# A change to a kernel

A Trainium2 kernel in raw Bass. Each change is traced through the code before it is run; then its result is given, and at the end why.

## The inputs

From the reference program:

~~~python
kernel_name = 'mk_gnn_resnorm_d1_gnn_r32_ce6c53'
~~~

The reference program's inputs, by name, type and shape:

~~~text
x: float32 [3125, 128]
src: int32 [53125]
dst: int32 [53125]
edge_attr_64: float32 [53125, 64]
L0_gnn_u: float32 [1, 4]
L0_gnn_W1: float32 [192, 128]
L0_gnn_b1: float32 [128]
L0_gnn_g1: float32 [128]
L0_gnn_be1: float32 [128]
L0_gnn_W2: float32 [256, 256]
L0_gnn_b2: float32 [256]
L0_gnn_g2: float32 [256]
L0_gnn_be2: float32 [256]
L0_gnn_Wl: float32 [256, 128]
L0_gnn_bl: float32 [128]
~~~

## The kernel

This version passes the check below. Parts that the changes do not touch are left out, as marked.

~~~python
from contextlib import ExitStack
import concourse.bass as bass
from concourse import mybir
F32 = mybir.dt.float32
BF16 = mybir.dt.bfloat16
I32 = mybir.dt.int32
ALU = mybir.AluOpType
ACT = mybir.ActivationFunctionType
AX_X = mybir.AxisListType.X
P = 128
EPS = 1e-5
TINY = 1e-20
TILES = 4
GROUP = TILES * P
U = 4
KEEP = 3
WIN = 64
BEYOND = 64
WIDE = 256
PE_FROM, PE_TO = 1, 19
PE_TILES = 2
PORTIONS = [(0, 7), (7, 14), (14, 21), (21, 25)]
def gnn_kernel(nc, x, src, dst, ea, W1, b1, g1, be1, W2, b2, g2, be2, Wl, bl, out):
    N, F = x.shape
    E, FE = ea.shape
    H2 = W2.shape[1] // P
    NT = 25
    PN = N // NT
    NG = (E + GROUP - 1) // GROUP
    NI = NG // U
    assert F == P and FE * 2 == P and NT * PN == N and NG == NI * U and H2 == 2
    LAST = E - (NG - 1) * GROUP
    LP = LAST // TILES
    LR = LAST - LP * TILES
    PAD = N
    YROWS = 25 * P
    NB = (N + WIDE) // WIDE
    NAGG = NB * WIDE
    assert NAGG >= N + WIN and NI % 2 == 0
    CH = 4 * PN
    CHUNKS = [(c, min(CH, N - c)) for c in range(0, N, CH)]
    NC = len(CHUNKS)
    DVE_MEAN = 2
    DVE_RELU = 6
    BATCH = [(t, min(4, NT - t)) for t in range(0, NT, 4)]
    DVE_NORM = [int(3 <= b < len(BATCH) - 1) for b in range(len(BATCH))]
    POOL_Z = list(range(1, len(BATCH) - 1))
    XLOADS = [BATCH[0:1], BATCH[1:2], BATCH[2:4], BATCH[4:]]
    YSAVES = [BATCH[0:2], BATCH[2:4], BATCH[4:6], BATCH[6:]]
    ytab = nc.dram_tensor("ytab", (YROWS, F), F32, kind="Internal").ap()
    h2x_dram = nc.dram_tensor("h2x_dram", (NT, P, H2 * PN), F32, kind="Internal").ap()
    spill = nc.dram_tensor("spill", (NI, P, TILES * F), F32, kind="Internal").ap()
    rc_dram = nc.dram_tensor("rc_dram", (N,), F32, kind="Internal").ap()
    hot_dram = nc.dram_tensor("hot_dram", (NI, P, U * TILES * WIN), BF16, kind="Internal").ap()
    ctx = ExitStack()
    with ctx:
        def sb(name, shape, dt=F32):
            return ctx.enter_context(nc.sbuf_tensor(name, shape, dt))
        def pb(name, shape):
            return ctx.enter_context(nc.psum_tensor(name, shape, F32))
        def sem(name):
            return ctx.enter_context(nc.semaphore(name))
        GF = TILES * F
# ... lines 64 to 70 left out
        ear = work2[:, 0:2, :]
        eat = work2[:, 2:4, :]
# ... lines 73 to 75 left out
        agg = sb("agg", [P, NAGG])
        cnt = sb("cnt", [P, NAGG])
# ... lines 78 to 80 left out
        ident = sb("ident", [P, P])
        w1x = sb("w1x", [P, F])
        w1e = sb("w1e", [P, 2, F])
# ... lines 84 to 91 left out
        RCN = NI // 2 - 5
        XTP = NT // RCN
        CUTS = [(0, PN // 16 * 16), (PN // 16 * 16, PN)]
        ROWS = [(0, (NG - 1) // 16 * 16), ((NG - 1) // 16 * 16, NG - 1)]
        NODEIN = 16 * ((H2 + len(CUTS)) * (RCN + 1) + 3 + 3 * H2)
        TAB = 16 * (len(CUTS) * len(YSAVES) + 1)
# ... lines 98 to 102 left out
        def tail(n):
            nonlocal at
            at -= n
            return res[:, at:at + n]
# ... lines 107 to 123 left out
        def head(n):
            nonlocal near
            near += n
            return res[:, near - n:near]
# ... lines 128 to 140 left out
        mv3 = head(NT * 2)
        rs3 = head(NT)
        nm3 = head(NT)
        colh = head(16)
        mv2 = head(2 * H2)
        assert H2 * N + NT * F + (H2 + H2 + 1) * P <= 9 * KEEP * GF and near <= (NI - 3) * KEEP * GF
        w2x = agg[:, 0:H2 * P]
        h2x = agg[:, H2 * P:H2 * P + H2 * PN]
        hot012 = agg[:, GF:GF + 21 * PE_TILES * P // 2].bitcast(BF16).rearrange("p (t e) -> p t e", t=21)
        assert H2 * P + H2 * PN <= GF and PORTIONS[-1] == (21, NT) and len(PORTIONS) == U
        def node_hot(t):
            return hot012[0:PN, t, :] if t < 21 else hot3[0:PN, t - 21, :]
        assert NT == NI - 1 and all((i + 1) * KEEP * GF <= NI * KEEP * GF - N + i * PN for i in range(NT))
        psT = [pb(f"psT{i}", [P, 512]) for i in range(2)]
        psH = [pb(f"psH{i}", [P, GF]) for i in range(2)]
        psC = [pb(f"psC{i}", [P, GF]) for i in range(2)]
        psS = pb("psS", [P, 512])
        psX = pb("psX", [P, 512])
        psA = [psH[0], psH[1], psC[0], psC[1]]
        psG = psC[1][:, 0:PE_TILES * F]
        negu = psX[:, 0:F].unsqueeze(1).broadcast_to([P, TILES, F])
        BANK = [psT[0], psT[1], psS] + psA
        s_x = [sem(f"x_loaded{k}") for k in range(len(XLOADS))]
        s_w1x = sem("w1x_loaded")
        s_w = sem("w_loaded")
# ... lines 166 to 173 left out
        s_rowt = sem("rows_turned")
        s_idx = sem("indices_ready")
        s_yhi = sem("y_high_part")
        s_ylow = sem("y_low_parts")
# ... lines 178 to 183 left out
        s_xt = sem("xt_ready")
        s_yps = sem("y_psum")
        s_ysb = sem("y_ready")
        s_zr = sem("zeros_ready")
        s_tab = sem("table_written")
        x_out = sem("w2_x_copied")
        x_saved = sem("w2_x_saved")
        ea_loaded = [sem(f"ea_loaded{i}") for i in range(2)]
        ea_turned = sem("ea_turned")
        eat_ready = sem("eat_ready")
        prod_ready = sem("ea_product_ready")
        gathered = [sem(f"gathered{i}") for i in range(U)]
        h_ready = sem("h_ready")
        sq_ready = sem("sq_ready")
        h_summed = sem("h_summed")
        sq_summed = sem("sq_summed")
        s_folded = sem("sums_folded")
        spilled = sem("spilled")
        hotb_ready = sem("hotb_ready")
        cnt_ps = sem("cnt_psum_ready")
        cnt_added = sem("cnt_added")
        s_set = sem("memory_preset")
        s_bn1 = sem("bn1_chain")
        s_sqrt1 = sem("bn1_sqrt")
        s_uin = sem("diag_u_ready")
# ... lines 209 to 261 left out
        def c(i, n=1):
            return col[:, i:i + n]
        def resg(i, q):
            return res[:, bass.ds((i * KEEP + q) * GF, GF)]
        def slot(i, q):
            return resg(i, q) if q < KEEP else away
        def sq_fold(k):
            return sq[:, 0, k * F:(k + 1) * F]
        def tiles(g):
            return g.rearrange("p (j f) -> p j f", j=TILES)
        def gathers_in(i, taken):
            if taken:
                return 16 * (TILES - PE_TILES) * (i + 1) + 16 * PE_TILES * PE_FROM
            if isinstance(i, int) and i < PE_FROM:
                return 16 * TILES * (i + 1)
            return 16 * TILES * (i + 1) - 16 * PE_TILES * (PE_TO - PE_FROM)
        def first(i, q, back_by):
            return isinstance(i, int) and U * i + q < back_by
        def normalise(act, b, zv, zov):
            t0, n = BATCH[b]
            act.wait_ge(s_ln, b + 1)
            for t in range(t0, t0 + n - DVE_NORM[b]):
                act.activation(zov[:, t, :], zv[:, t, :], ACT.Identity, bias=nm3[0:PN, t:t + 1],
                               scale=rs3[0:PN, t:t + 1]).then_inc(s_zo, 1)
        def counts_out(q):
            q.dma_start(cntc[0:PN, :], cnt[0:1, 0:N]).then_inc(s_cc, 16)
        def counts_to_dram(q):
            q.wait_ge(s_rc, 2)
            q.dma_start(rc_dram.rearrange("(p t) -> p t", t=NT), cntc[0:PN, :]).then_inc(s_rcd, 16)
        def counts_back(q):
            q.wait_ge(s_rcd, 16)
            for part in range(2):
                cut = slice(part * NAGG // 2, min(N, (part + 1) * NAGG // 2))
                q.dma_start(cnt[:, cut], rc_dram[cut].partition_broadcast(P)).then_inc(s_rcb, 16)
        def invert_counts(dve):
            dve.wait_ge(s_cc, 16)
            dve.tensor_scalar(cntc[0:PN, :], cntc[0:PN, :], 1.0, None, ALU.max).then_inc(s_rc, 1)
            dve.wait_ge(s_rc, 1)
            dve.reciprocal(cntc[0:PN, :], cntc[0:PN, :]).then_inc(s_rc, 1)
        def general(dve, resg):
# ... lines 302 to 310 left out
            dve.tensor_tensor(loc[:, :, :], loc[:, :, :],
                              psT[0][:, 0:NG].unsqueeze(1).broadcast_to([P, TILES, NG]), ALU.add).then_inc(g_iota, 1)
            with dve.Fori(0, NI) as i:
                for q in range(U):
# ... lines 315 to 321 left out
                    with dve.Fori(0, NB) as b:
# ... lines 323 to 327 left out
                        dve.wait_ge(g_hot, NB * g + b + 1)
                        dve.tensor_scalar(now, now, float(WIDE), None, ALU.add).then_inc(g_iota, 1)
                        dve.wait_ge(g_summed, NB * g + b + 1)
                        a = agg[:, bass.ds(b * WIDE, WIDE)]
                        n = cnt[:, bass.ds(b * WIDE, WIDE)]
                        dve.tensor_tensor(a, a, psH[0][:, 0:WIDE], ALU.add)
                        dve.tensor_tensor(n, n, psH[1][:, 0:WIDE], ALU.add).then_inc(g_added, 1)
                        dve.wait_ge(g_added, NB * g + b + 1)
            none = res[:, NI * KEEP * GF - NAGG:NI * KEEP * GF]
            dve.tensor_scalar(none, cnt[:, :], 0.0, None, ALU.is_equal).then_inc(g_added, 1)
            dve.wait_ge(g_added, NB * NG + 1)
            dve.sem_inc(s_masked, 1)
# ... lines 340 to 346 left out
        def _(sp):
# ... lines 348 to 353 left out
            sp.wait_ge(s_w, 1)
            sp.dma_start(w1e[0:FE, 0, :], W1[F:F + FE, :]).then_inc(s_cols, 16)
            sp.dma_start(w1e[FE:P, 1, :], W1[F:F + FE, :]).then_inc(s_cols, 16)
            sp.dma_start(w2x, W2[0:F, :]).then_inc(s_cols, 16)
            for k, v in ((C_G, g1), (C_BE, be1), (C_B1, b1)):
                sp.dma_start(c(k), v.rearrange("(p a) -> p a", a=1)).then_inc(s_cols, 16)
            sp.wait_ge(s_zr, 1)
            sp.dma_start(ytab[N:YROWS, :], zeros[0:YROWS - N, :]).then_inc(s_tab, 16)
            def load_ea(i, q):
                if not first(i, q, 2):
                    sp.wait_ge(ea_turned, U * i + q - 1)
                s = ea_loaded[q % 2]
                sp.dma_start(ear[:, q % 2, :],
                             ea[bass.ds((i * U + q) * GROUP, GROUP), :].rearrange(
                                 "(p j) f -> p (j f)", j=TILES)).then_inc(s, 16)
# ... lines 369 to 373 left out
            for part in YSAVES:
# ... lines 375 to 377 left out
                for a, b in CUTS:
                    sp.dma_start(yv[a:b, t:t + n, :], ysv[a:b, t:t + n, :]).then_inc(s_tab, 16)
            def load_src(i):
                if not (isinstance(i, int) and i == PE_FROM):
                    sp.wait_ge(src_down, i - PE_FROM)
                    sp.sem_inc(slot_passed, 1)
                sp.dma_start(srcb, src[bass.ds((i * U + U - 1) * GROUP, GROUP)].partition_broadcast(P)
                             ).then_inc(src_loaded, 16)
# ... lines 386 to 400 left out
            for q in range(U - 1):
                load_ea(NI - 1, q)
            sp.wait_ge(ea_turned, NG - 2)
            sp.wait_ge(s_tab, TAB)
            e0 = (NG - 1) * GROUP
            s = ea_loaded[1]
# ... lines 407 to 421 left out
            def load_hot(i, par):
                sp.dma_start((hotb, hotb2)[par][:, :, :].rearrange("p q w -> p (q w)"),
                             hot_dram[bass.ds(i, 1), :, :].rearrange("a p w -> (a p) w")
                             ).then_inc(hot_back[par], 16)
            def load_back(i):
                sp.wait_ge(m_ready, U * i + 1)
                sp.sem_inc(slot_passed, 1)
                sp.wait_ge(reload, 16 * (i + 1))
                sp.sem_inc(slot_passed, 1)
                sp.dma_start(resg(i, 0), spill[bass.ds(i + 1, 1), :, :].rearrange("a p f -> (a p) f")
                             ).then_inc(reload, 16)
            h2v = h2.rearrange("p (h t c) -> p h t c", h=H2, t=NT)
            xnv2 = xn[0:PN, :].rearrange("p (t f) -> p t f", t=NT)
            def load_nodes(k, half):
                for h in range(H2 if half == 0 else 0):
                    sp.dma_start(h2v[:, h, bass.ds(k * XTP, XTP), :],
                                 h2x_dram[bass.ds(k * XTP, XTP), :, h * PN:(h + 1) * PN].rearrange("t p c -> p t c")
                                 ).then_inc(s_nodein, 16)
                if half == 1:
                    for a, b in CUTS:
                        sp.dma_start(xnv2[a:b, bass.ds(k * XTP, XTP), :],
                                     x[bass.ds(k * XTP * PN, XTP * PN), :].rearrange("(t p) f -> p t f", p=PN)[a:b]
                                     ).then_inc(s_nodein, 16)
            def load_rest():
                for h in range(H2):
                    sp.dma_start(h2v[:, h, RCN * XTP:NT, :],
                                 h2x_dram[RCN * XTP:NT, :, h * PN:(h + 1) * PN].rearrange("t p c -> p t c")
                                 ).then_inc(s_nodein, 16)
                for a, b in CUTS:
                    sp.dma_start(xnv2[a:b, RCN * XTP:NT, :],
                                 x[RCN * XTP * PN:N, :].rearrange("(t p) f -> p t f", p=PN)[a:b]).then_inc(s_nodein, 16)
            def load_weights():
                sp.dma_start(w2, W2[F:2 * F, :]).then_inc(s_nodein, 16)
                sp.dma_start(wl.rearrange("p (k c) -> p k c", k=H2), Wl.rearrange("(k p) c -> p k c", k=H2)
                             ).then_inc(s_nodein, 16)
                sp.dma_start(blr[0:PN, :], bl.partition_broadcast(PN)).then_inc(s_nodein, 16)
# ... lines 458 to 464 left out
                def load_step(i, par):
                    sp.wait_ge(hotf_ready, U * (i - 1))
                    sp.sem_inc(slot_passed, 1)
                    load_hot(i, par)
                    load_back(i - 1)
# ... lines 470 to 510 left out
        def _(pool):
            pool.memset(srow.bitcast(I32), PAD)
            pool.memset(drow.bitcast(I32), PAD).then_inc(s_rowset, 1)
            pool.memset(ident[:, :], 0.0).then_inc(s_pool, 1)
            pool.wait_ge(s_pool, 1)
            pool.affine_select(out=ident[:, :], in_=ident[:, :], compare_op=ALU.not_equal, fill=1.0, base=0,
                               pattern=[[-1, P]], channel_multiplier=1).then_inc(s_ident, 1)
            pool.memset(zeros, 0.0).then_inc(s_zr, 1)
            pool.iota(iota[:, :], [[1, WIN]], base=0, channel_multiplier=0,
                      allow_small_or_imprecise_dtypes=True)
            pool.memset(onesb[:, :], 1.0)
            pool.memset(ones[:, :], 1.0)
            pool.memset(epsc[:, :], EPS)
            pool.iota(down, [[0, 1]], base=0, channel_multiplier=-NT, allow_small_or_imprecise_dtypes=True)
            pool.memset(cnt[:, :], 0.0)
            pool.drain().then_inc(s_set, 1)
            pool.wait_ge(s_tab, TAB)
            pool.wait_ge(s_idx, 1)
            def gather(i, q):
                g = U * i + q
                if g >= U:
                    pool.wait_ge(h_ready, g - U + 1)
                if q == KEEP and i:
                    pool.wait_ge(spilled, 16 * i)
                    pool.wait_ge(sq_ready, g - U + 1)
                    pool.wait_ge(h_summed, g - U + 1)
                if i == NI - 1 and q == 0:
                    pool.wait_ge(cnt_ps, NT)
                rows = res[:, (i * KEEP + q) * GF:(i * KEEP + q + 1) * GF] if q < KEEP else away
                for j in range(TILES - PE_TILES if q == U - 1 and PE_FROM <= i < PE_TO else TILES):
                    pool.indirect_dma_start(
                        rows[:, j * F:(j + 1) * F], None, ytab,
                        bass.IndirectOffsetOnAxis(ap=srci[:, j, g:g + 1], axis=0)
                    ).then_inc(gathered[q], 16)
            for i in range(NI):
                for q in range(U):
                    gather(i, q)
            def add_window(i, q):
                g = U * i + q
                base = nc.values_load(basei[0:1, bass.ds(g, 1)], engines=(mybir.EngineType.Pool,), min_val=0,
                                      max_val=N, skip_runtime_bounds_check_because="dst holds node numbers")
                pool.wait_ge(wsum_ready, g + 1)
                if not first(i, q, 1):
                    pool.wait_ge(agg_added, g)
                w = agg[:, bass.ds(base, WIN)]
                pool.tensor_tensor(w, w, wsum[:, q, :], ALU.add).then_inc(agg_added, 1)
            wide = pool.value_load(rowi[0:1, 0:1], min_val=0, max_val=N)
            pool.wait_ge(agg_set, 2)
            pool.tensor_scalar(agg[:, :], agg[:, :], c(C_U), -1.0, ALU.mult, ALU.mult).then_inc(agg_set, 1)
            pool.wait_ge(agg_set, 3)
            with pool.If(wide < WIN):
# ... lines 562 to 575 left out
            pool.wait_ge(s_nodein, NODEIN)
            pool.tensor_scalar(nbl[0:PN, :], blr[0:PN, :], -1.0, None, ALU.mult).then_inc(s_bl, 1)
            for t in range(NT):
                rows = xn[0:PN, t * F:(t + 1) * F]
# ... lines 580 to 588 left out
        def _(pe):
            pe.wait_ge(s_ident, 1)
            def turn_lists():
                pe.wait_ge(s_rowf, 2)
                for k, r in enumerate((srowf, drowf)):
                    rv = r[0:NG, :].rearrange("g (p j) -> g j p", j=TILES)
                    for j in range(TILES):
                        last = pe.transpose((psS, psX)[k][:, j * NG:(j + 1) * NG], rv[:, j, :], ident[0:NG, 0:NG])
                    last.then_inc(s_rowt, 1)
                pe.transpose(psT[0][0:1, 0:NG], rowst[0:NG, 0:1], ident[0:NG, 0:NG])
                pe.transpose(psT[1][0:1, 0:NG], rowst[0:NG, 2:3], ident[0:NG, 0:NG]).then_inc(s_rowt, 1)
            xv = xn0[0:PN, :].rearrange("p (t f) -> p t f", t=NT)
            xtv = xt0.rearrange("f (p t) -> f t p", t=NT)
            def turn_x(b):
                t0, n = BATCH[b]
                pe.wait_ge(s_x[next(k for k, part in enumerate(XLOADS) if BATCH[b] in part)], 16 * len(CUTS))
                if b >= 2:
                    pe.wait_ge(s_xt, b - 1)
                for t in range(n):
                    last = pe.transpose(psC[b % 2][:, t * PN:(t + 1) * PN], xv[:, t0 + t, :], ident[0:PN, 0:PN])
                last.then_inc(s_xps, 1)
            LISTS = len(BATCH) - 1
            turn_x(0)
            for b, (t0, n) in enumerate(BATCH):
# ... lines 613 to 624 left out
                last.then_inc(s_yps, 1)
            pe.wait_ge(s_idx, 1)
            pe.wait_ge(s_set, 1)
            pe.wait_ge(s_wsgn, 2)
            def take_rows(i, q):
                n = U * (i - PE_FROM) + q
                if q == 0:
                    pe.wait_ge(rows_out, i - PE_FROM + 1)
                pe.wait_ge(nodes_hot, n + 1)
                for t in range(*PORTIONS[q]):
                    for a in range(PE_TILES):
                        for k in range(3):
                            last = pe.matmul(psG[:, a * F:(a + 1) * F], node_hot(t)[:, a * P:(a + 1) * P],
                                             ypart[0:PN, k, t, :], start=(t == 0 and a == 0 and k == 0), stop=False)
                last.then_inc(nodes_used, 1)
            def product(i, q, taking):
                g = U * i + q
                onto_rows = taking and q == U - 1
                pe.wait_ge(ea_loaded[q % 2], 16 * (2 * i + q // 2 + 1) if not (isinstance(i, int) and g == NG - 1)
                           else 16 * (2 * i + q // 2 + 4))
                if not first(i, q, 2):
                    pe.wait_ge(eat_ready, g - 1)
                for b in range(2):
                    last = pe.transpose(psT[q % 2][:, b * P:(b + 1) * P], ear[:, q % 2, b * P:(b + 1) * P], ident[:, :])
                last.then_inc(ea_turned, 1)
                if onto_rows:
                    take_rows(i, q)
                pe.wait_ge(eat_ready, g + 1)
                if not first(i, q, 2):
                    pe.wait_ge(h_ready, g - 1)
                for b in range(2):
                    last = pe.matmul(psG if onto_rows and b else psH[q % 2][:, b * 2 * F:(b + 1) * 2 * F],
                                     eat[:, q % 2, b * P:(b + 1) * P], w1e[:, :, :].rearrange("p a f -> p (a f)"),
                                     start=not (onto_rows and b), stop=True)
                last.then_inc(prod_ready, 1)
            def counts(i):
                turned_out = not (isinstance(i, int) and i == NI - 1)
                pe.wait_ge(hotb_ready, U * (i + 1))
                if not (isinstance(i, int) and i == 0):
                    pe.wait_ge(cnt_added, U * i)
                for q in range(U):
                    for j in range(TILES):
                        last = pe.matmul(psC[0][:, q * WIN:(q + 1) * WIN], onesb[:, :], hotb[:, q, j * WIN:(j + 1) * WIN],
                                  start=(j == 0), stop=(j == TILES - 1))
                for h in range(H2 if turned_out else 0):
                    last = pe.matmul(psC[0][:, U * WIN + h * PN:U * WIN + (h + 1) * PN], w2x[:, h * P:(h + 1) * P],
                              xt0[:, bass.ds(i * PN, PN)], start=True, stop=True)
                last.then_inc(cnt_ps, 1)
            def edge_step(i, taking):
                for q in range(U):
                    product(i, q, taking)
                    if taking and q < U - 1:
                        take_rows(i, q)
                counts(i)
            pe.sem_inc(nodes_used, U)
            edge_step(0, False)
            pe.wait_ge(s_ylow, 2)
            with pe.Fori(PE_FROM, PE_TO) as i:
                edge_step(i, True)
            with pe.Fori(PE_TO, NI - 1) as i:
                edge_step(i, False)
            edge_step(NI - 1, False)
            for k in range(2):
                pe.wait_ge(s_folded, k + 1)
                last = pe.matmul(psT[0][:, k:k + 1], sq_fold(k), ones[:, :], start=True, stop=True)
            last.then_inc(s_folded, 1)
            pe.wait_ge(s_uin, 1)
            pe.matmul(psX[:, 0:F], work[:, 3, F:2 * F], work[:, 3, 0:F], start=True, stop=True).then_inc(s_ups, 1)
            wide = pe.value_load(rowi[0:1, 0:1], min_val=0, max_val=N)
            def window_sum(i, q):
                g = U * i + q
                pe.wait_ge(m_ready, g + 1)
                pe.wait_ge(hotf_ready, g + 1)
                if not first(i, q, 4):
                    pe.wait_ge(wsum_ready, g - 3)
                for j in range(TILES):
                    n = min(WIN + BEYOND, (TILES - j) * WIN)
                    last = pe.matmul(psA[q][:, 0:n], mx[:, q, j * F:(j + 1) * F], hotf[:, q, j * WIN:j * WIN + n],
                                     start=(j == 0), stop=(j == TILES - 1))
                last.then_inc(summed, 1)
# ... lines 705 to 711 left out
            with pe.Else():
                pe.wait_ge(g_base, 1)
                pe.matmul(psT[0][:, 0:NG], work[0:1, 3, F:2 * F], work[0:1, 2, 0:NG], start=True,
                          stop=True).then_inc(g_base, 1)
                with pe.Fori(0, NG) as g:
                    with pe.Fori(0, NB) as b:
# ... lines 718 to 732 left out
            for k, (n, h) in enumerate(prods):
                c0, cw = CHUNKS[n]
                if n < DVE_MEAN:
                    pe.wait_ge(s_mean, n + 1)
                else:
                    pe.wait_ge(s_meanp, n + 1 - DVE_MEAN)
                if k >= len(BANK):
                    pe.wait_ge(s_h2, k - len(BANK) + 1)
                pe.matmul(BANK[k % len(BANK)][:, 0:cw], w2[:, h * P:(h + 1) * P], agg[:, c0:c0 + cw], start=True,
                          stop=True).then_inc(s_h2ps, 1)
            pe.wait_ge(s_h2, len(prods))
            for b, (t0, n) in enumerate(BATCH):
                pe.wait_ge(s_h2r, b + 1 if b < DVE_RELU else H2 * (b + 1) - DVE_RELU)
                pe.wait_ge(s_h2rd, min(b + 1, DVE_RELU))
                if b >= 4:
                    pe.wait_ge(s_relu, b - 3)
                for t in range(n):
                    o = BANK[b % 4][0:PN, t * F:(t + 1) * F]
                    for h in range(H2):
                        n0 = h * N + (t0 + t) * PN
                        last = pe.matmul(o, h2r[:, n0:n0 + PN], wl[:, h * F:(h + 1) * F], start=(h == 0),
                                         stop=(h == H2 - 1))
                last.then_inc(s_ops, 1)
        @block.scalar
        def _(act):
            act.dma_start(w1x[:, :], W1[0:F, :]).then_inc(s_w1x, 16)
            act.dma_start(gbc, g1.partition_broadcast(P)).then_inc(s_w1x, 16)
            act.wait_ge(s_rowset, 1)
            for r, d in ((srow, src), (drow, dst)):
                for a, b in ROWS:
                    act.dma_start(r[a:b, :].bitcast(I32),
                                  d[a * GROUP:b * GROUP].rearrange("(g e) -> g e", e=GROUP)).then_inc(s_rows, 16)
                act.dma_start(r[NG - 1:NG, 0:LAST].bitcast(I32),
                              d[(NG - 1) * GROUP:E].rearrange("(g e) -> g e", g=1)).then_inc(s_rows, 16)
            for b, (t, n) in enumerate(BATCH):
                act.wait_ge(s_yps, b + 1)
                act.activation(ysb[0:PN, t * F:(t + n) * F], psH[b % 2][0:PN, 0:n * F], ACT.Copy).then_inc(s_ysb, 1)
            act.wait_ge(s_ysb, len(BATCH))
            act.activation(ypart[0:PN, 0, :, :].rearrange("p t f -> p (t f)"), ysb[0:PN, :], ACT.Copy
                           ).then_inc(s_yhi, 1)
            def turned(i, q):
                g = U * i + q
                act.wait_ge(ea_turned, g + 1)
                if not first(i, q, 2):
                    act.wait_ge(prod_ready, g - 1)
                act.activation(eat[:, q % 2, :], psT[q % 2][:, 0:2 * P], ACT.Copy).then_inc(eat_ready, 1)
            def squares(i, q):
                g = U * i + q
                act.wait_ge(h_ready, g + 1)
                if q == KEEP:
                    act.dma_start(spill[bass.ds(i, 1), :, :].rearrange("a p f -> (a p) f"), away).then_inc(spilled, 16)
                elif q == KEEP - 1:
                    act.wait_ge(hotb_ready, U * i + U)
                    act.dma_start(hot_dram[bass.ds(i, 1), :, :].rearrange("a p w -> (a p) w"),
                                  hotb[:, :, :].rearrange("p q w -> p (q w)")).then_inc(hot_saved, 16)
                if not first(i, q, 2):
                    act.wait_ge(sq_summed, g - 1)
                act.activation(sq[:, q % 2, :], slot(i, q), ACT.Square).then_inc(sq_ready, 1)
            def x_product_out(i):
                act.wait_ge(cnt_ps, i + 1)
                if not (isinstance(i, int) and i == 0):
                    act.wait_ge(x_saved, 16 * i)
                act.activation(h2x, psC[0][:, U * WIN:U * WIN + H2 * PN], ACT.Copy).then_inc(x_out, 1)
                act.wait_ge(x_out, i + 1)
                act.dma_start(h2x_dram[bass.ds(i, 1), :, :].rearrange("a p c -> (a p) c"), h2x).then_inc(x_saved, 16)
            def less_partition(i):
                act.wait_ge(src_loaded, 16 * (i - PE_FROM + 1))
                if not (isinstance(i, int) and i == PE_FROM):
                    act.wait_ge(nodes_hot, U * (i - PE_FROM))
                act.activation(srcd.rearrange("p (j e) -> p j e", j=PE_TILES),
                               srcb.rearrange("p (e j) -> p j e", j=TILES)[:, TILES - PE_TILES:TILES, :],
                               ACT.Identity, bias=down).then_inc(src_down, 1)
            def rows_taken(i):
                act.wait_ge(prod_ready, U * (i + 1))
                act.wait_ge(spilled, 16 * i)
                act.wait_ge(h_summed, U * i)
                act.activation(away[:, GF - PE_TILES * F:GF], psG, ACT.Copy).then_inc(rows_out, 1)
            def edge_step(i, taken, spread):
                for q in range(U):
                    if taken and q == U - 1:
                        rows_taken(i)
                    if q < U - 1:
                        turned(i, q + 1)
                    elif not (isinstance(i, int) and i == NI - 1):
                        turned(i + 1, 0)
                    if q == 0 and not (isinstance(i, int) and i == 0):
                        x_product_out(i - 1)
                    if isinstance(i, int) and U * i + q == 0:
                        act.wait_ge(s_ylow, 1)
                        act.activation(ypart[0:PN, 1, :, :].rearrange("p t f -> p (t f)"), xn0[0:PN, :], ACT.Copy
                                       ).then_inc(s_yhi, 1)
                    squares(i, q)
                    if q == 1 and spread:
                        less_partition(i + 1)
            act.wait_ge(s_idx, 1)
            turned(0, 0)
            act.sem_inc(rows_out, 1)
            edge_step(0, False, True)
            act.wait_ge(s_tab, TAB)
            with act.Fori(PE_FROM, PE_TO - 1) as i:
                edge_step(i, True, True)
            edge_step(PE_TO - 1, True, False)
            with act.Fori(PE_TO, NI - 1) as i:
                edge_step(i, False, False)
            edge_step(NI - 1, False, False)
            act.wait_ge(s_bn1, 4)
            act.activation(c(C_SD), c(C_V), ACT.Sqrt).then_inc(s_sqrt1, 1)
            wide = act.value_load(rowi[0:1, 0:1], min_val=0, max_val=N)
            def hot_rows(i, q, par, uses):
                g = U * i + q
                if q == 0:
                    act.wait_ge(hot_back[par], 16 * uses)
                if not first(i, q, 4):
                    act.wait_ge(summed, g - 3)
                act.activation(hotf[:, q, :], (hotb, hotb2)[par][:, q, :], ACT.Copy).then_inc(hotf_ready, 1)
            def window_out(i, q):
                g = U * i + q
                act.wait_ge(summed, g + 1)
                if not first(i, q, 4):
                    act.wait_ge(agg_added, g - 3)
                act.activation(wsum[:, q, :], psA[q][:, 0:WIN], ACT.Copy).then_inc(wsum_ready, 1)
            def spread_step(i, par, uses):
                for q in range(U):
                    hot_rows(i, q, par, uses)
                    if q >= 2:
                        window_out(i, q - 2)
                    elif not (isinstance(i, int) and i == 0):
                        window_out(i - 1, q + 2)
            act.wait_ge(prod_ready, NG)
            with act.If(wide < WIN):
                for par in range(2):
# ... lines 864 to 884 left out
            def relu(n):
                c0, cw = CHUNKS[n]
                for h in range(H2 if n >= DVE_RELU else 1):
                    act.activation(h2r[:, h * N + c0:h * N + c0 + cw], h2[:, h * N + c0:h * N + c0 + cw], ACT.Relu,
                                   bias=colh[:, 12 + h:13 + h], scale=colh[:, 10 + h:11 + h]).then_inc(s_h2r, 1)
# ... lines 890 to 894 left out
                               ).then_inc(s_sqrt3, 1)
                if b >= 1:
                    normalise(act, b - 1, zv, zov)
            normalise(act, len(BATCH) - 1, zv, zov)
        @block.vector
        def _(dve):
            chain = [0]
            def link(ins):
                chain[0] += 1
                ins.then_inc(s_dv, 1)
                dve.wait_ge(s_dv, chain[0])
            dve.memset(w1e[:, :, :], 0.0).then_inc(s_w, 1)
            dve.wait_ge(s_w1x, 32)
            link(dve.tensor_scalar(sgn, gbc, 0.0, 2.0, ALU.is_ge, ALU.mult))
            link(dve.tensor_scalar(sgn, sgn, -1.0, None, ALU.add))
            dve.tensor_tensor(w1x[:, :], w1x[:, :], sgn, ALU.mult).then_inc(s_wsgn, 1)
            xtv = xt0.rearrange("f (p t) -> f t p", t=NT)
            def turned_x(b):
                t0, n = BATCH[b]
                dve.wait_ge(s_xps, b + 1)
                dve.tensor_copy(xtv[:, t0:t0 + n, :], psC[b % 2][:, 0:n * PN].rearrange("f (t p) -> f t p", t=n)
                                ).then_inc(s_xt, 1)
            turned_x(0)
            turned_x(1)
            dve.wait_ge(s_rows, 96)
            dve.tensor_copy(srowf[0:NG, :], srow[0:NG, :].bitcast(I32))
            link(dve.tensor_copy(drowf[0:NG, :], drow[0:NG, :].bitcast(I32)))
            turned_x(2)
            dve.tensor_reduce(rowst[0:NG, 0:1], drowf[0:NG, :], AX_X, ALU.min)
            turned_x(3)
            link(dve.tensor_reduce(rowst[0:NG, 1:2], drowf[0:NG, :], AX_X, ALU.max))
            turned_x(4)
            dve.tensor_scalar(drowf[0:NG, :], drowf[0:NG, :], rowst[0:NG, 0:1], None, ALU.subtract).then_inc(s_rowf, 1)
            dve.tensor_tensor(rowst[0:NG, 2:3], rowst[0:NG, 1:2], rowst[0:NG, 0:1], ALU.subtract).then_inc(s_rowf, 1)
            for b in range(5, len(BATCH)):
# ... lines 930 to 939 left out
            link(dve.tensor_copy(basei[0:1, :], psT[0][0:1, 0:NG]))
            dve.memset(col[:, C_M:C_M + 1], 0.0).then_inc(s_idx, 1)
            def onehot_b(i, q):
                g = U * i + q
                if q == 0 and not (isinstance(i, int) and i == 0):
                    dve.wait_ge(cnt_ps, i)
                    dve.wait_ge(hot_saved, 16 * i)
                dve.tensor_tensor(hotb[:, q, :].rearrange("p (j w) -> p j w", j=TILES),
                                  iota[:, :].unsqueeze(1).broadcast_to([P, TILES, WIN]),
                                  loc[:, :, bass.ds(g, 1)].broadcast_to([P, TILES, WIN]), ALU.is_equal).then_inc(hotb_ready, 1)
            def add_counts(i):
                dve.wait_ge(cnt_ps, i + 1)
                if not (isinstance(i, int) and i == NI - 1):
                    dve.wait_ge(x_out, i + 1)
                for q in range(U):
                    g = U * i + q
                    base = dve.value_load(basei[0:1, bass.ds(g, 1)], min_val=0, max_val=N)
                    if not first(i, q, 1):
                        dve.wait_ge(cnt_added, g)
                    w = cnt[:, bass.ds(base, WIN)]
                    dve.tensor_tensor(w, w, psC[0][:, q * WIN:(q + 1) * WIN], ALU.add).then_inc(cnt_added, 1)
            def make_h(i, q, taken):
                g = U * i + q
                n = (TILES - PE_TILES if taken and q == U - 1 else TILES) * F
                dve.wait_ge(prod_ready, g + 1)
                dve.wait_ge(gathered[q], gathers_in(i, taken) if q == U - 1 else 64 * (i + 1))
                if n < GF:
                    dve.wait_ge(rows_out, i - PE_FROM + 2)
                dve.tensor_tensor(slot(i, q)[:, 0:n], psH[q % 2][:, 0:n], slot(i, q)[:, 0:n], ALU.add
                                  ).then_inc(h_ready, 1)
            def node_onehots(i, q):
                n = U * (i - PE_FROM) + q
                if q == 0:
                    dve.wait_ge(src_down, i - PE_FROM + 1)
                dve.wait_ge(nodes_used, n + 1)
                for t in range(*PORTIONS[q]):
                    last = dve.tensor_scalar(node_hot(t), srcd[0:PN, :], float(t), None, ALU.is_equal)
                last.then_inc(nodes_hot, 1)
            def sum_h(i, q):
                g = U * i + q
                dve.wait_ge(h_ready, g + 1)
                if not first(i, q, 1):
                    dve.wait_ge(h_summed, g)
                dve.tensor_tensor(psS[:, :], slot(i, q), psS[:, :], ALU.add).then_inc(h_summed, 1)
            def sum_sq(i, q):
                g = U * i + q
                dve.wait_ge(sq_ready, g + 1)
                if not first(i, q, 1):
                    dve.wait_ge(sq_summed, g)
                dve.tensor_tensor(psX[:, :], sq[:, q % 2, :], psX[:, :], ALU.add).then_inc(sq_summed, 1)
            def fold(k, ps):
                dve.tensor_reduce(sq_fold(k), ps[:, :].rearrange("p (j f) -> p f j", j=TILES), AX_X, ALU.add
                                  ).then_inc(s_folded, 1)
            def low_part(k):
                dve.wait_ge(s_yhi, k + 1)
                dve.tensor_tensor((xn0[0:PN, :], ypart[0:PN, 2, :, :].rearrange("p t f -> p (t f)"))[k],
                                  (ysb, xn0)[k][0:PN, :], ypart[0:PN, k, :, :].rearrange("p t f -> p (t f)"),
                                  ALU.subtract).then_inc(s_ylow, 1)
            def edge_step(i, taken, taking_on):
                for q in range(U):
                    make_h(i, q, taken)
                    if isinstance(i, int) and U * i + q == 0:
                        low_part(1)
                    if taken and q < 2:
                        node_onehots(i, q + 2)
                    elif taking_on and q >= 2:
                        node_onehots(i + 1, q - 2)
                    if q < U - 1:
                        onehot_b(i, q + 1)
                    elif not (isinstance(i, int) and i == NI - 1):
                        onehot_b(i + 1, 0)
                    sum_h(i, q)
                    if q == 1 and not (isinstance(i, int) and i == 0):
                        add_counts(i - 1)
                    if isinstance(i, int) and U * i + q == NG - 1:
                        dve.wait_ge(h_summed, NG)
                        dve.wait_ge(sq_summed, NG - 1)
                        fold(0, psS)
                    sum_sq(i, q)
                if isinstance(i, int) and i == NI - 1:
                    add_counts(i)
            dve.wait_ge(s_set, 1)
            dve.wait_ge(s_idx, 1)
            link(dve.tensor_scalar(c(C_AG), c(C_G), 0.0, 2.0, ALU.is_ge, ALU.mult))
            link(dve.tensor_scalar(c(C_AG), c(C_AG), -1.0, None, ALU.add))
            link(dve.tensor_tensor(c(C_B1), c(C_B1), c(C_AG), ALU.mult))
            link(dve.tensor_tensor(c(C_AG), c(C_G), c(C_AG), ALU.mult))
# ... lines 1027 to 1040 left out
            def mark_edgeless(half):
                if half == 0:
                    dve.wait_ge(x_saved, 16 * NT)
                cut = slice(half * NAGG // 2, (half + 1) * NAGG // 2)
                dve.tensor_scalar(agg[:, cut], cnt[:, cut], 0.0, None, ALU.is_equal).then_inc(agg_set, 1)
            dve.wait_ge(cnt_added, NG)
            dve.wait_ge(sq_summed, NG)
            fold(1, psX)
            mark_edgeless(0)
            def bn(ins):
                bnc[0] += 1
                ins.then_inc(s_bn1, 1)
                dve.wait_ge(s_bn1, bnc[0])
# ... lines 1054 to 1071 left out
            def maxes(i, q):
                g = U * i + q
                if not first(i, q, 4):
                    dve.wait_ge(summed, g - 3)
                if q < KEEP:
                    hin = resg(i, q)
                else:
                    dve.wait_ge(reload, 16 * (i + 1))
                    hin = back if isinstance(i, int) and i == 0 else resg(i - 1, 0)
                dve.tensor_tensor(tiles(mx[:, q, :]), tiles(hin), negu, ALU.max).then_inc(m_ready, 1)
            def sum_step(i):
                for q in range(U):
                    maxes(i, q)
# ... lines 1085 to 1093 left out
            dve.wait_ge(s_nodein, NODEIN)
            dve.tensor_scalar(w2, w2, c(C_S), None, ALU.mult).then_inc(s_w2s, 1)
            dve.wait_ge(sums_over, 1)
            dve.wait_ge(s_rcb, 32)
# ... lines 1098 to 1118 left out
            def b2n(ins):
                bn2[0] += 1
                ins.then_inc(s_bn2, 1)
                dve.wait_ge(s_bn2, bn2[0])
# ... lines 1123 to 1136 left out
            for k in range(DVE_RELU + 1):
                for part, n in ((0, k), (1, k - 1)):
# ... lines 1139 to 1145 left out
                    else:
                        dve.wait_ge(s_h2n, n + 1)
                        dve.tensor_scalar(h2r[:, N + c0:N + c0 + cw], hc, 0.0, None, ALU.max).then_inc(s_h2rd, 1)
            zv = z[0:PN, :].rearrange("p (t f) -> p t f", t=NT)
            b3 = bs3[0:PN, :].rearrange("p (t s) -> p t s", s=6)
            m3 = mv3[0:PN, :].rearrange("p (t s) -> p t s", s=2)
            def out_max(b):
                t0, n = BATCH[b]
                dve.wait_ge(s_ops, b + 1)
                dve.tensor_tensor(zv[:, t0:t0 + n, :],
                                  BANK[b % 4][0:PN, 0:n * F].rearrange("p (t f) -> p t f", t=n),
                                  nbl[0:PN, :].unsqueeze(1).broadcast_to([PN, n, F]), ALU.max).then_inc(s_relu, 1)
                if b not in POOL_Z:
                    zb = z[0:PN, t0 * F:(t0 + n) * F]
                    dve.wait_ge(s_relu, b + 1)
                    dve.tensor_tensor(zb, zb, xn[0:PN, t0 * F:(t0 + n) * F], ALU.add).then_inc(s_zd, 1)
            def row_stats(b):
                t0, n = BATCH[b]
                if b in POOL_Z:
                    dve.wait_ge(s_z, POOL_Z.index(b) + 1)
                else:
                    dve.wait_ge(s_zd, b + 1 - sum(k < b for k in POOL_Z))
                for t in range(t0, t0 + n):
                    ins = dve.bn_stats(b3[:, t, :], zv[:, t, :])
                ins.then_inc(s_rst, 1)
            def join_stats(b):
                t0, n = BATCH[b]
                dve.wait_ge(s_rst, b + 1)
                for t in range(t0, t0 + n):
                    ins = dve.bn_aggr(m3[:, t, :], b3[:, t, :])
                ins.then_inc(s_rag, 1)
            def rstd(b):
                t0, n = BATCH[b]
                dve.wait_ge(s_sqrt3, b + 1)
                dve.reciprocal(rs3[0:PN, t0:t0 + n], rs3[0:PN, t0:t0 + n]).then_inc(s_rs, 1)
            def shift(b):
                t0, n = BATCH[b]
                dve.wait_ge(s_rs, b + 1)
                dve.scalar_tensor_tensor(out=nm3[0:PN, t0:t0 + n], in0=m3[:, t0:t0 + n, 0], scalar=-1.0,
                                         in1=rs3[0:PN, t0:t0 + n], op0=ALU.mult, op1=ALU.mult).then_inc(s_ln, 1)
            zov = zo[0:PN, :].rearrange("p (t f) -> p t f", t=NT)
            def norm_last(b):
                t = sum(BATCH[b]) - 1
                if DVE_NORM[b]:
                    dve.wait_ge(s_ln, b + 1)
                    dve.tensor_scalar(zov[:, t, :], zv[:, t, :], rs3[0:PN, t:t + 1], nm3[0:PN, t:t + 1], ALU.mult,
                                      ALU.add).then_inc(s_zod, 1)
            dve.wait_ge(s_bl, 2)
            NBT = len(BATCH)
# ... lines 1195 to 1202 left out
_INS = ['x', 'src', 'dst', 'edge_attr_64', 'L0_gnn_W1', 'L0_gnn_b1', 'L0_gnn_g1', 'L0_gnn_be1', 'L0_gnn_W2',
        'L0_gnn_b2', 'L0_gnn_g2', 'L0_gnn_be2', 'L0_gnn_Wl', 'L0_gnn_bl']
def kernel(**inputs):
# ... lines 1206 to 1210 left out
    for name in _INS:
        a = np.ascontiguousarray(inputs[name])
        arrays[f"in_{name}"] = a
        args.append(nc.dram_tensor(f"in_{name}", a.shape, mybir.dt.from_np(a.dtype), kind="ExternalInput").ap())
    shape = inputs['x'].shape
    args.append(nc.dram_tensor("out_dram", shape, F32, kind="ExternalOutput").ap())
# ... lines 1217 to 1220 left out
~~~

## The check

Each version is built for the chip and then run in the instruction-level simulator with its race detector on. The run must end, and the outputs must be finite and agree with the reference within bounds. A version can fail by a data race, a semaphore race, a deadlock, NaN or inf, wrong values, a read of memory that it has not written, or a refusal by the build. The simulator fills memory that was never written with NaN and refuses most reads of bytes that still belong to an earlier tile. The race detector takes semaphore waits and drains, with what follows from them, as order. Queue order serves between TensorE's matmuls and transposes, except in the row-tile case below; on another engine it does not order a compute instruction's write after an earlier compute instruction's read, whatever the distance. It also counts as data races, when nothing orders them, two engines on one PSUM bank and 32-partition quadrant, reads included; two matmuls from different row tiles of one tiling mode into one bank and quadrant; and two Pool instructions in which different Q7 cores both read or both write the same 16 partitions, the cores being counted from each operand's start partition. A wait on an engine's compute instruction covers its earlier compute instructions. Most reads of SBUF or PSUM bytes last written under another tensor's name are refused, padding included.

## Change 1, to the kernel above

~~~diff
--- before.py
+++ after.py
@@ -20,6 +20,7 @@
 PE_FROM, PE_TO = 1, 19
 PE_TILES = 2
 PORTIONS = [(0, 7), (7, 14), (14, 21), (21, 25)]
+EARLY = 3
 def gnn_kernel(nc, x, src, dst, ea, W1, b1, g1, be1, W2, b2, g2, be2, Wl, bl, out):
     N, F = x.shape
     E, FE = ea.shape
@@ -150,6 +151,9 @@
         assert H2 * P + H2 * PN <= GF and PORTIONS[-1] == (21, NT) and len(PORTIONS) == U
         def node_hot(t):
             return hot012[0:PN, t, :] if t < 21 else hot3[0:PN, t - 21, :]
+        assert H2 * P + H2 * PN <= GF
+        xgt = [agg[:, (1 + k) * GF:(2 + k) * GF] for k in range(2)]
+        srci0 = agg[:, 3 * GF:3 * GF + EARLY * TILES].bitcast(I32).rearrange("p (g j) -> p g j", g=EARLY)
         assert NT == NI - 1 and all((i + 1) * KEEP * GF <= NI * KEEP * GF - N + i * PN for i in range(NT))
         psT = [pb(f"psT{i}", [P, 512]) for i in range(2)]
         psH = [pb(f"psH{i}", [P, GF]) for i in range(2)]
@@ -193,6 +197,10 @@
         eat_ready = sem("eat_ready")
         prod_ready = sem("ea_product_ready")
         gathered = [sem(f"gathered{i}") for i in range(U)]
+        s_src0 = sem("first_sources_loaded")
+        x_gathered = [sem(f"x_rows_gathered{i}") for i in range(EARLY)]
+        xg_turned = sem("x_rows_turned")
+        xg_copied = sem("x_rows_copied")
         h_ready = sem("h_ready")
         sq_ready = sem("sq_ready")
         h_summed = sem("h_summed")
@@ -522,13 +530,17 @@
             pool.memset(ones[:, :], 1.0)
             pool.memset(epsc[:, :], EPS)
             pool.iota(down, [[0, 1]], base=0, channel_multiplier=-NT, allow_small_or_imprecise_dtypes=True)
-            pool.memset(cnt[:, :], 0.0)
             pool.drain().then_inc(s_set, 1)
-            pool.wait_ge(s_tab, TAB)
-            pool.wait_ge(s_idx, 1)
+            def gather_x(q):
+                rows = slot(0, q)
+                for j in range(TILES):
+                    pool.indirect_dma_start(
+                        rows[:, j * F:(j + 1) * F], None, x,
+                        bass.IndirectOffsetOnAxis(ap=srci0[:, q, j:j + 1], axis=0)
+                    ).then_inc(x_gathered[q], 16)
             def gather(i, q):
                 g = U * i + q
-                if g >= U:
+                if i >= 2:
                     pool.wait_ge(h_ready, g - U + 1)
                 if q == KEEP and i:
                     pool.wait_ge(spilled, 16 * i)
@@ -542,8 +554,13 @@
                         rows[:, j * F:(j + 1) * F], None, ytab,
                         bass.IndirectOffsetOnAxis(ap=srci[:, j, g:g + 1], axis=0)
                     ).then_inc(gathered[q], 16)
+            pool.wait_ge(s_src0, 16)
+            for q in range(EARLY):
+                gather_x(q)
+            pool.wait_ge(s_tab, TAB)
+            pool.wait_ge(s_idx, 1)
             for i in range(NI):
-                for q in range(U):
+                for q in range(EARLY if i == 0 else 0, U):
                     gather(i, q)
             def add_window(i, q):
                 g = U * i + q
@@ -654,8 +671,36 @@
                     pe.wait_ge(h_ready, g - 1)
                 for b in range(2):
                     last = pe.matmul(psG if onto_rows and b else psH[q % 2][:, b * 2 * F:(b + 1) * 2 * F],
-                                     eat[:, q % 2, b * P:(b + 1) * P], w1e[:, :, :].rearrange("p a f -> p (a f)"),
-                                     start=not (onto_rows and b), stop=True)
+                              eat[:, q % 2, b * P:(b + 1) * P], w1e[:, :, :].rearrange("p a f -> p (a f)"),
+                              start=not (onto_rows and b), stop=True)
+                last.then_inc(prod_ready, 1)
+            def turn_first(q):
+                pe.wait_ge(ea_loaded[q % 2], 16 * (q // 2 + 1))
+                if q >= 2:
+                    pe.wait_ge(eat_ready, q - 1)
+                for b in range(2):
+                    last = pe.transpose(psT[q % 2][:, b * P:(b + 1) * P], ear[:, q % 2, b * P:(b + 1) * P], ident[:, :])
+                last.then_inc(ea_turned, 1)
+                if q < EARLY:
+                    pe.wait_ge(x_gathered[q], 64)
+                    if q >= 2:
+                        pe.wait_ge(xg_copied, q - 1)
+                    for j in range(TILES):
+                        last = pe.transpose(psC[q % 2][:, j * P:(j + 1) * P], slot(0, q)[:, j * F:(j + 1) * F],
+                                            ident[:, :])
+                    last.then_inc(xg_turned, 1)
+            def product_first(q):
+                pe.wait_ge(eat_ready, q + 1)
+                if q >= 2:
+                    pe.wait_ge(h_ready, q - 1)
+                for b in range(2):
+                    last = pe.matmul(psH[q % 2][:, b * 2 * F:(b + 1) * 2 * F], eat[:, q % 2, b * P:(b + 1) * P],
+                                     w1e[:, :, :].rearrange("p a f -> p (a f)"), start=(b == 0), stop=(q >= EARLY and b == 1))
+                if q < EARLY:
+                    pe.wait_ge(xg_copied, q + 1)
+                    for j in range(TILES):
+                        last = pe.matmul(psH[q % 2][:, j * F:(j + 1) * F], xgt[q % 2][:, j * P:(j + 1) * P], w1x[:, :],
+                                         start=False, stop=(j == TILES - 1))
                 last.then_inc(prod_ready, 1)
             def counts(i):
                 turned_out = not (isinstance(i, int) and i == NI - 1)
@@ -677,7 +722,12 @@
                         take_rows(i, q)
                 counts(i)
             pe.sem_inc(nodes_used, U)
-            edge_step(0, False)
+            turn_first(0)
+            for q in range(U):
+                if q < U - 1:
+                    turn_first(q + 1)
+                product_first(q)
+            counts(0)
             pe.wait_ge(s_ylow, 2)
             with pe.Fori(PE_FROM, PE_TO) as i:
                 edge_step(i, True)
@@ -755,6 +805,7 @@
                 last.then_inc(s_ops, 1)
         @block.scalar
         def _(act):
+            act.dma_start(srci0, src[0:EARLY * GROUP].rearrange("(g p j) -> p g j", p=P, j=TILES)).then_inc(s_src0, 16)
             act.dma_start(w1x[:, :], W1[0:F, :]).then_inc(s_w1x, 16)
             act.dma_start(gbc, g1.partition_broadcast(P)).then_inc(s_w1x, 16)
             act.wait_ge(s_rowset, 1)
@@ -776,6 +827,11 @@
                 if not first(i, q, 2):
                     act.wait_ge(prod_ready, g - 1)
                 act.activation(eat[:, q % 2, :], psT[q % 2][:, 0:2 * P], ACT.Copy).then_inc(eat_ready, 1)
+            def x_rows_out(q):
+                act.wait_ge(xg_turned, q + 1)
+                if q >= 2:
+                    act.wait_ge(prod_ready, q - 1)
+                act.activation(xgt[q % 2], psC[q % 2][:, :], ACT.Copy).then_inc(xg_copied, 1)
             def squares(i, q):
                 g = U * i + q
                 act.wait_ge(h_ready, g + 1)
@@ -813,11 +869,13 @@
                         rows_taken(i)
                     if q < U - 1:
                         turned(i, q + 1)
+                        if isinstance(i, int) and i == 0 and q + 1 < EARLY:
+                            x_rows_out(q + 1)
                     elif not (isinstance(i, int) and i == NI - 1):
                         turned(i + 1, 0)
                     if q == 0 and not (isinstance(i, int) and i == 0):
                         x_product_out(i - 1)
-                    if isinstance(i, int) and U * i + q == 0:
+                    if isinstance(i, int) and U * i + q == 1:
                         act.wait_ge(s_ylow, 1)
                         act.activation(ypart[0:PN, 1, :, :].rearrange("p t f -> p (t f)"), xn0[0:PN, :], ACT.Copy
                                        ).then_inc(s_yhi, 1)
@@ -826,6 +884,7 @@
                         less_partition(i + 1)
             act.wait_ge(s_idx, 1)
             turned(0, 0)
+            x_rows_out(0)
             act.sem_inc(rows_out, 1)
             edge_step(0, False, True)
             act.wait_ge(s_tab, TAB)
@@ -904,6 +963,7 @@
                 ins.then_inc(s_dv, 1)
                 dve.wait_ge(s_dv, chain[0])
             dve.memset(w1e[:, :, :], 0.0).then_inc(s_w, 1)
+            dve.memset(cnt[:, :], 0.0)
             dve.wait_ge(s_w1x, 32)
             link(dve.tensor_scalar(sgn, gbc, 0.0, 2.0, ALU.is_ge, ALU.mult))
             link(dve.tensor_scalar(sgn, sgn, -1.0, None, ALU.add))
@@ -962,7 +1022,10 @@
                 g = U * i + q
                 n = (TILES - PE_TILES if taken and q == U - 1 else TILES) * F
                 dve.wait_ge(prod_ready, g + 1)
-                dve.wait_ge(gathered[q], gathers_in(i, taken) if q == U - 1 else 64 * (i + 1))
+                if isinstance(i, int) and i == 0 and q < EARLY:
+                    dve.tensor_copy(slot(i, q), psH[q % 2][:, :]).then_inc(h_ready, 1)
+                    return
+                dve.wait_ge(gathered[q], 64 * i if q < EARLY else gathers_in(i, taken))
                 if n < GF:
                     dve.wait_ge(rows_out, i - PE_FROM + 2)
                 dve.tensor_tensor(slot(i, q)[:, 0:n], psH[q % 2][:, 0:n], slot(i, q)[:, 0:n], ALU.add
@@ -998,7 +1061,7 @@
             def edge_step(i, taken, taking_on):
                 for q in range(U):
                     make_h(i, q, taken)
-                    if isinstance(i, int) and U * i + q == 0:
+                    if isinstance(i, int) and U * i + q == 1:
                         low_part(1)
                     if taken and q < 2:
                         node_onehots(i, q + 2)
~~~

### Trace

1. Hunks, in order.
   - `EARLY = 3`; views `xgt` (agg floats 512:1024 and 1024:1536) and `srci0` (agg 1536:1548, as int32).
   - Six semaphores: `s_src0`, three `x_gathered`, `xg_turned`, `xg_copied`.
   - Pool: the `cnt` memset goes; `gather_x(0..2)` fetches rows of `x` into res slots 0..2 before the `s_tab` wait; `gather` waits on `h_ready` only for `i >= 2`; (0,0..2) is skipped.
   - PE: `turn_first`/`product_first` replace `edge_step(0, False)`, on psT, psC, psH.
   - ACT: the `srci0` load, `x_rows_out`, and the ypart copy moved from q=0 to q=1.
   - DVE: `cnt` memset; `make_h` copies for i=0, q<3, and waits 64*i afterwards; `low_part(1)` moves to q=1.

2. Sizes. NT=25 gives NI=26 and NG=104. PN is at most 128, and hot012 ends at agg float 512+2688=3200. So `srci0`, ending at 1548, fits wherever hot012 fits. h2x ends at 256+2*PN <= 512, so it does not touch `xgt[0]`. No SBUF is added. Res holds 78 slots of 512 floats.

3. Index layout. `srci0` holds src[g*512+p*4+j] at [p,g,j], and `ear` loads "(p j) f", so tile j, partition p is the same edge in both. Groups 0..2 are full, so every index is a real row of `x`. ACT's first instruction loads `srci0`, Pool waits `s_src0 >= 16`, and the offset operand is an int32 [P,1]. The load has its own semaphore. Sound.

4. Do gather_x's writes into slots 0..2 (floats 0:1536), without `s_idx`, hit anything still live? Buffers built by `tail` come off the end of res, and the printed assertion on the slots reads as if xt0 lay in the last N floats. Lines 64 to 140 are partly left out, so the remaining early views cannot be placed. The printed lines show no reader at the front of res at that time.

5. PE against ACT, by hand.
   - PE `turn_first(0)`: ea_turned 1, x_gathered[0] 64, psC[0], xg_turned 1. `turn_first(1)`: ea_turned 2, psC[1], xg_turned 2.
   - ACT: eat_ready 1, xg_copied 1, then eat_ready 2 and xg_copied 2 in q=0, before `squares(0,0)`.
   - PE `product_first(0)`: eat_ready 1, xg_copied 1, prod_ready 1.
   - PE `turn_first(2)`: eat_ready >= 1 and xg_copied >= 1 free psT[0] and psC[0]; ea_turned 3, xg_turned 3.
   - PE `product_first(1)`: prod_ready 2. `turn_first(3)`: eat_ready >= 2; ea_turned 4.
   - ACT q=1: `turned(0,2)` with prod_ready >= 1, then `x_rows_out(2)`, whose prod_ready >= 1 frees `xgt[0]`.
   - PE `product_first(2)`: h_ready >= 1, xg_copied 3, prod_ready 3. Then q=3: eat_ready 4, h_ready 2, prod_ready 4.
   Each wait is met by an increment earlier in some queue. No cycle.

6. Does `low_part(1)` at q=1 block? DVE waits s_yhi 2. ACT gives it at q=1 before `squares(0,1)`, after s_ylow 1, `x_rows_out(2)` and `squares(0,0)`, which needs h_ready 1. DVE has given h_ready 1 by then. DVE's `sum_sq(0,0)` needs sq_ready 1, also already given. PE needs s_ylow 2 only after `counts(0)`, whose hotb_ready 4 comes from DVE's q=2 pass. It closes, provided low_part(0), on unprinted lines, runs beforehand as it did.

7. psC ownership. DVE's `turned_x` reads psC[0] and psC[1] before `s_idx`, and PE waits `s_idx`. `counts(0)` rewrites psC[0] after PE has waited xg_copied 3. `take_rows(1,·)` writes psG in psC[1]; its last reader, `x_rows_out(1)`, is covered by xg_copied 2. No two engines share the bank unordered.

8. Accumulation in psH. The b=0 matmul starts the bank on all 128 partitions, writing columns 0:256. The b=1 matmul with start=False finds clear bits in 256:512 and overwrites. The four x products then add. The Trainium skill says a start clears bits over the whole 2 KiB bank and that a matmul without it overwrites where the bit is clear, so this is exact. At q=3 the x products are absent, and b=1 still overwrites cleanly. On the chip, columns whose last matmul has stop=False remain readable, since the skill reports the last flag has no effect; here the last matmul into each psH bank (j=3, or b=1 at q=3) has stop=True.

9. Values. psC holds x rows transposed [F, edge]; lhsT=`xgt`, rhs=`w1x` gives [edge, F] into columns j*F. PE waited `s_wsgn` 2, so w1x carries its signs. ysb is a plain copy of the y product and ytab is written from it, so the sum equals eaW + y. `make_h` then copies psH into the slot; prod_ready follows PE's transposes of that slot and, through them, x_gathered.

10. Do `xgt` and `srci0` collide with hot012? Portion 0 writes tiles 0..6, floats 512:1408, inside `node_onehots(1,0)` at DVE q=2. That follows `make_h(0,2)`, which waited prod_ready 3, when all three groups have read `xgt`. Portion 1 writes floats 1408:2304 at q=3, over `srci0`; prod_ready 3 implies x_gathered[2] = 64, so all twelve gathers have finished. With EARLY=3, q=2 is the first safe point, and it is met.

11. Removed h_ready wait for i=1. gather(1,0..2) write fresh slots 3..5. On `gathered[q]` these are now the first increments, so `64*i` = 64 at i=1 is met only by them. gather(2,q) waits h_ready 5+q, i.e. `make_h(1,q)`, which waited for 64. At i=25 the wait is 1600 = 25 trips * 64. For q=3, gather(0,3) gives 64 and `gathers_in(0, False)` is 64; gather(1,3) still waits spilled 16, sq_ready 4 and h_summed 4. No mixed increments.

12. `cnt` memset on DVE. Is the first `add_counts` read ordered after it? Order between these two DVE instructions needs a wait or an explicit drain; the `link` calls following the memset increment s_dv and wait, and a wait on a later DVE instruction covers the earlier one. Pool no longer touches `cnt` early, and the s_set drain still covers ones, onesb and iota.

13. load_ea(0,2) waits ea_turned 1 and load_ea(0,3) waits ea_turned 2; both come before anything that needs those groups. ea_turned 4 now stands behind product 1 instead of product 2, and behind PE's new x_gathered and xg_copied waits. Part of SP's order is left out, and no printed wait ties load_ea(0,3) to product 2.

14. Weighing. No fault was followed to an end. The riskiest new access is `xgt` and `srci0` inside hot012's bytes, closed by `make_h(0,2)`'s wait on prod_ready 3 ahead of `node_onehots(1,0)`. The residue is unprinted early views in agg or res. The forecast is that the version runs to the end with correct values.

Verdict before the run: it passes the check (chance of passing: 81 in 100).

### Result

The version passed the check. It also gave the right result on a Trainium2 chip.

## Why change 1 passed

A near version deadlocked:

~~~text
DeadlockException: Deadlock detected!
simulate(): machine quiescent with 13 timeline(s) still parked — deadlock:
  Core 0: PE waits for DVE, DVE waits for ACT, ACT waits for PE.
  The program has branches, so an instruction said to be still to come may never run.
  Core 0: PE is stuck at I-2369 (RegisterMove, just after kernel.py:715): y_low_parts (Sem117) is 1 and must be >= 2. DVE I-3678 (TensorTensor, kernel.py:1058) would add 1, but DVE is stuck at it.
  Core 0: DVE is stuck at I-3678 (TensorTensor, kernel.py:1058): y_high_part (Sem116) is 1 and must be >= 2. ACT I-3068 (Activation, kernel.py:880) would add 1, but comes 2 instructions after I-3065, where ACT is stuck.
[cut]
~~~

From that version to this one:

~~~diff
--- before.py
+++ after.py
@@ -876,5 +876,5 @@
                     if q == 0 and not (isinstance(i, int) and i == 0):
                         x_product_out(i - 1)
-                    if isinstance(i, int) and U * i + q == U - 1:
+                    if isinstance(i, int) and U * i + q == 1:
                         act.wait_ge(s_ylow, 1)
                         act.activation(ypart[0:PN, 1, :, :].rearrange("p t f -> p (t f)"), xn0[0:PN, :], ACT.Copy
@@ -1062,5 +1062,5 @@
                 for q in range(U):
                     make_h(i, q, taken)
-                    if isinstance(i, int) and U * i + q == U - 1:
+                    if isinstance(i, int) and U * i + q == 1:
                         low_part(1)
                     if taken and q < 2:
~~~

The place most easily broken is the position of ACT's second `ypart` copy and of DVE's `low_part(1)`, both now under `U * i + q == 1`. PE runs `pe.wait_ge(s_ylow, 2)` after `counts(0)` and before its first trip with i=1, and only that trip raises `ea_turned` to 5. The second `s_ylow` count comes from `low_part(1)`, which waits `s_yhi` 2, which ACT's copy gives. So ACT must reach that copy without needing `ea_turned` 5.

At q=1 it does: the branch before the copy is `turned(i, q + 1)`, that is `turned(0, 2)`, needing `ea_turned` 3, which `turn_first(2)` gives. `x_rows_out(2)` needs `xg_turned` 3 from the same call. `squares(0,0)` needs only `h_ready` 1.

The near version had both conditions at `U - 1`. At q=3 ACT first runs `turned(i + 1, 0)`, which waits `ea_turned` 5. The message shows the ring: PE has `y_low_parts` at 1 and needs 2, DVE has `y_high_part` at 1 and needs 2, and ACT is stuck at I-3065, two instructions before the copy I-3068 stands in line to give it. I-3065 is likely that `ea_turned` wait; the printed part does not name it. The rule comes from the code: an engine's queue runs in order, so an increment behind a wait cannot serve that wait.

The trace in hindsight. Step 6 decided it, with step 5's counts: it puts ACT's copy at q=1 behind waits that are already met, and places PE's `s_ylow` 2 after `counts(0)`. It did not name the q=3 danger, `turned(1, 0)` needing `ea_turned` 5, which the near run exposes. Recounted values agree: `ea_turned` 3, `hotb_ready` 4, `h_ready` 5+q, 1600, floats 1408 and 2304. 

Steps 4, 6 (its proviso on `low_part(0)`) and 13 rested on left-out lines. The pass settles, for the simulator, the doubts about unprinted early views in res and agg and about SP's order; the chip run gave the right result separately.

To carry over. When a copy that feeds another engine is moved to a later trip of an unrolled first step, list every wait ahead of it in its new place. Check that none needs an increment that stands behind the consumer's own wait, here PE's `s_ylow` 2.
